# A change to a kernel

A Trainium2 kernel in Tile. Each change is traced through the code before it is run; then its result is given, and at the end why.

## The inputs

The reference program's inputs, by name, type and shape:

~~~text
L0_attn_hidden_states: float32 [8, 2048, 256]
L0_attn_W_in: float32 [256, 1288]
L0_attn_conv_w: float32 [768, 4]
L0_attn_conv_b: float32 [768]
L0_attn_dt_bias: float32 [8]
L0_attn_A_log: float32 [8]
L0_attn_D: float32 [8]
L0_attn_norm_w: float32 [512]
L0_attn_W_out: float32 [512, 256]
L0_ffn_gate_w: float32 [256, 8]
L0_ffn_gate_b: float32 [8]
L0_ffn_expert_w: float32 [8, 256, 256]
L0_ffn_expert_b: float32 [8, 256]
L0_c: float32 [8, 256]
L0_wmod: float32 [256, 1536]
~~~

## The kernel

This version passes the check below.

~~~python
import heapq
from contextlib import ExitStack
import concourse.bass as bass
import concourse.tile as tile
from concourse import mybir
from concourse.bass import ts
from concourse.masks import make_identity, make_upper_triangular
from concourse._compat import with_exitstack
F32 = mybir.dt.float32
AF = mybir.ActivationFunctionType
ALU = mybir.AluOpType
AX = mybir.AxisListType
P = 128
D_STATE = 128
D_CONV = 4
HEADDIM = 64
THRESHOLD = 0.1
EPS = 1e-5
GATE_MIN = 0.25
@with_exitstack
def kernel_body(
    ctx: ExitStack,
    tc: tile.TileContext,
    x: bass.AP,
    w_in: bass.AP,
    conv_w: bass.AP,
    conv_b: bass.AP,
    dt_bias: bass.AP,
    a_log: bass.AP,
    d_skip: bass.AP,
    norm_w: bass.AP,
    w_out: bass.AP,
    gate_w: bass.AP,
    gate_b: bass.AP,
    expert_w: bass.AP,
    expert_b: bass.AP,
    cond: bass.AP,
    wmod: bass.AP,
    out: bass.AP,
):
    nc = tc.nc
    B, L, DM = x.shape
    NPROJ = w_in.shape[1]
    DI = w_out.shape[0]
    NH = dt_bias.shape[0]
    NE = gate_w.shape[1]
    CD = conv_w.shape[0]
    KD = DM // P
    MI = DI // P
    MC = CD // P
    MB, MCC = MI, MI + 1
    T = 512
    NC = T // P
    NSB = L // T
    HALO = D_CONV - 1
    QD = P // NC
    assert NH <= QD and NH == 2 * MI and D_STATE == P and L % T == 0 and DI == NH * HEADDIM and DI <= 512 and CD == DI + 2 * P
    n_names = [0]
    def new(pool, shape, tag, bufs=None):
        n_names[0] += 1
        kw = {} if bufs is None else {"bufs": bufs}
        return pool.tile(shape, F32, tag=tag, name=f"{tag}_{n_names[0]}", **kw)
    const = ctx.enter_context(tc.tile_pool(name="const", bufs=1))
    psum = ctx.enter_context(tc.tile_pool(name="psum", bufs=1, space=bass.MemoryType.PSUM))
    N_BANKS = 8
    MOST = {"ex": 3, "pj": 2, "y": 2, "m": 4}
    ident = new(const, [P, P], "ident")
    make_identity(nc, ident)
    masks = new(const, [P, 2, P], "masks")
    ones, upper = masks[:, 0, :], masks[:, 1, :]
    nc.gpsimd.memset(ones, 1.0)
    make_upper_triangular(nc, upper, val=1.0, diag=True)
    neg_half = new(const, [P, NC], "neg_half")
    nc.gpsimd.memset(neg_half, -0.5)
    io = ctx.enter_context(tc.tile_pool(name="io", bufs=5))
    pb = ctx.enter_context(tc.tile_pool(name="per_batch", bufs=2))
    blk = ctx.enter_context(tc.tile_pool(name="block", bufs=2))
    chk = ctx.enter_context(tc.tile_pool(name="chunk", bufs=2))
    sml = ctx.enter_context(tc.tile_pool(name="small", bufs=2))
    dram = ctx.enter_context(tc.tile_pool(name="dram", bufs=2, space=bass.MemoryType.DRAM))
    order = [(b, s) for b in range(B) for s in range(NSB)]
    def load(b, s):
        xt = new(io, [P, NC, DM], "xt")
        nc.sync.dma_start(out=xt, in_=x[b, ts(s, T), :].rearrange("(c p) d -> p c d", p=P))
        return xt
    def columns(dst, src, first, count):
        nc.sync.dma_start(
            out=dst, in_=src[:, first : first + count].rearrange("(k p) n -> p k n", p=P)
        )
    cond_sb = new(sml, [B, DM], "cond_sb", bufs=1)
    nc.scalar.dma_start(out=cond_sb, in_=cond)
    nc.scalar.activation(cond_sb, cond_sb, AF.Silu)
    wpp = [new(blk, [P, KD, T], "ht1") for _ in range(2)]
    w_in_sb = new(const, [P, KD, NPROJ], "w_in_sb")
    wgate = new(const, [P, KD, 2, DM], "wgate")
    wo_n = new(const, [P, MI, DM], "wo_n")
    we_sb = new(const, [P, KD, NE, DM], "we_sb")
    conv_w_sb = new(const, [P, MC, D_CONV], "conv_w_sb")
    conv_b_sb = new(const, [P, MC], "conv_b_sb")
    norm_sb = new(const, [P, MI], "norm_sb")
    gate_w_sb = new(const, [P, KD, QD], "gate_w_sb")
    nc.gpsimd.memset(gate_w_sb, 0.0)
    d_ch = new(const, [P, MI], "d_ch")
    eb_sb = new(const, [P, NC, DM], "eb_sb")
    nc.gpsimd.memset(eb_sb, 0.0)
    heads = {name: new(const, [P, 1], name) for name in ("dt_bias", "a_log")}
    for t in heads.values():
        nc.gpsimd.memset(t, 0.0)
    heads["gate_b"] = new(const, [P, NE], "gate_b")
    w_dt = new(const, [P, KD, QD], "w_dt")
    nc.gpsimd.memset(w_dt, 0.0)
    a_neg = new(const, [P, 1], "a_neg")
    first_x = new(io, [P, NC, DM], "xt")
    for c in range(NC):
        nc.sync.dma_start(out=first_x[:, c, :], in_=x[0, ts(c, P), :])
    columns(wpp[0], wmod, 0, 2 * DM)
    columns(w_in_sb[:, :, DI:], w_in, DI, NPROJ - DI)
    with nc.allow_non_contiguous_dma(reason="small vectors, an element or a few per partition"):
        nc.sync.dma_start(out=conv_w_sb, in_=conv_w.rearrange("(m p) k -> p m k", p=P))
        nc.sync.dma_start(out=conv_b_sb, in_=conv_b.rearrange("(m p) -> p m", p=P))
        columns(w_in_sb[:, :, :DI], w_in, 0, DI)
        for name, v in (("dt_bias", dt_bias), ("a_log", a_log)):
            for c in range(NC):
                nc.sync.dma_start(
                    out=heads[name][c * QD : c * QD + NH, :], in_=v.unsqueeze(1)
                )
        for q in range(2):
            nc.sync.dma_start(
                out=d_ch[ts(q, HEADDIM), :],
                in_=d_skip.rearrange("(m q) -> q m", q=2)[q].partition_broadcast(HEADDIM),
            )
        second_x = load(*order[1])
        nc.sync.dma_start(out=norm_sb, in_=norm_w.rearrange("(m p) -> p m", p=P))
        nc.sync.dma_start(out=wo_n, in_=w_out.rearrange("(m p) o -> p m o", p=P))
        for g, part in enumerate((2, 5)):
            columns(wgate[:, :, g, :], wmod, part * DM, DM)
        columns(wpp[1], wmod, 3 * DM, 2 * DM)
        nc.sync.dma_start(
            out=gate_w_sb[:, :, :NE], in_=gate_w.rearrange("(k p) e -> p k e", p=P)
        )
    nc.sync.dma_start(out=heads["gate_b"], in_=gate_b.partition_broadcast(P))
    def expert_weights():
        for c in range(NC):
            nc.sync.dma_start(out=eb_sb[c * QD : c * QD + NE, c, :], in_=expert_b)
        for e in range(NE):
            nc.sync.dma_start(
                out=we_sb[:, :, e, :], in_=expert_w[e].rearrange("(k p) o -> p k o", p=P)
            )
            yield 2.0
    def head_weights():
        nc.gpsimd.tensor_copy(w_dt[:, :, :NH], w_in_sb[:, :, DI + CD : NPROJ])
        nc.scalar.activation(a_neg, heads["a_log"], AF.Exp)
        nc.gpsimd.tensor_scalar(a_neg, a_neg, -1.0, None, ALU.mult)
        yield
    events, clock, n_events = [], [0.0], [0]
    def at(time, stage):
        heapq.heappush(events, (time, n_events[0], stage))
        n_events[0] += 1
    def after(delay, stage):
        at(clock[0] + delay, stage)
    def run():
        while events:
            clock[0], _, stage = heapq.heappop(events)
            delay = next(stage, None)
            if delay is not None:
                after(delay, stage)
    free_at, holder = [-1e9 + i for i in range(N_BANKS)], [None] * N_BANKS
    bank_of = {}
    def take(use, count=1):
        while True:
            now = clock[0]
            idle = sorted((t, i) for i, t in enumerate(free_at) if t <= now)
            held = sum(h == use and t > now for h, t in zip(holder, free_at))
            if len(idle) >= count and held + count <= MOST[use]:
                break
            yield 0.2
        got = []
        for _, i in idle[:count]:
            free_at[i], holder[i] = 1e9, use
            got.append(new(psum, [P, 512], f"bank{i}"))
            bank_of[got[-1].tensor.name] = i
        return got[0] if count == 1 else got
    def give(ps):
        free_at[bank_of.pop(ps.tensor.name)] = clock[0] + READ_TIME
    def until(d, *steps):
        while any(step not in d for step in steps):
            yield 0.2
    info = [{} for _ in order]
    gated, carry = {}, {}
    def per_head(t):
        return t.unsqueeze(2).to_broadcast([P, NH, HEADDIM])
    def by_head(t):
        return t.rearrange("p (h d) -> p h d", d=HEADDIM)
    def over(t):
        return t.unsqueeze(2).to_broadcast([P, NC, NE])
    def fetch(n):
        info[n]["x"] = (first_x, second_x)[n] if n < 2 else load(*order[n])
        yield
    mod_pp = new(const, [P, 4, KD, B], "mod_pp")
    ct = new(const, [P, KD, B], "ct")
    def condition():
        for k in range(KD):
            ps = yield from take("m")
            nc.tensor.transpose(ps[:, :B], cond_sb[:, ts(k, P)], ident[:B, :B])
            nc.scalar.copy(ct[:, k, :], ps[:, :B])
            give(ps)
        yield from modulation(0, 30.0)
    def warm():
        ps = yield from take("m")
        yield 40.9
        for _ in range(WARM):
            nc.tensor.matmul(ps[:, :P], ones, upper, start=True, stop=True)
        give(ps)
    def modulation(half, later=1.0):
        ps = yield from take("m")
        for n in range(2):
            for d in range(KD):
                for k in range(KD):
                    nc.tensor.matmul(
                        ps[:, ts(n * KD + d, B)], wpp[half][:, k, n * DM + d * P :][:, :P],
                        ct[:, k, :], start=(k == 0), stop=(k == KD - 1),
                    )
        yield later
        for n in range(2):
            nc.vector.tensor_scalar(
                mod_pp[:, 2 * half + n], ps[:, ts(n, KD * B)].rearrange("p (d b) -> p d b", b=B),
                float(n), None, ALU.add,
            )
        give(ps)
    def output_weights():
        for m in range(MI):
            nc.gpsimd.tensor_scalar(
                wo_n[:, m, :], wo_n[:, m, :], norm_sb[:, m : m + 1], None, ALU.mult
            )
        yield
    def batch_gates(b):
        rows = new(pb, [P, KD, P], "rows", bufs=1)
        nc.vector.tensor_copy(rows, ct[:, :, b : b + 1].to_broadcast([P, KD, P]))
        yield 1.0
        ps = yield from take("m")
        for k in range(KD):
            nc.tensor.matmul(
                ps, rows[:, k, :], wgate[:, k].rearrange("p g n -> p (g n)"),
                start=(k == 0), stop=(k == KD - 1),
            )
        yield 2.5
        sign = new(pb, [P, 2 * DM], "sign", bufs=1)
        gates = new(pb, [P, 2, DM], "gates")
        gf = gates.rearrange("p g n -> p (g n)")
        nc.vector.tensor_scalar(sign, ps, 0.0, 2.0, ALU.is_ge, ALU.mult)
        nc.vector.tensor_scalar(gf, ps, -1.0, None, ALU.mult)
        nc.vector.scalar_tensor_tensor(gf, ps, GATE_MIN, gf, ALU.max, ALU.max)
        nc.vector.scalar_tensor_tensor(gf, sign, -1.0, gf, ALU.add, ALU.mult)
        give(ps)
        yield 3.0
        wo = new(pb, [P, MI, DM], "wo")
        nc.gpsimd.tensor_mul(wo, wo_n, gates[:, 0:1, :].to_broadcast([P, MI, DM]))
        gated[b] = wo, gates[:, 1:2, :]
    def inv_sqrt(res, src, scale):
        n = res.shape[1]
        nc.gpsimd.tensor_scalar(res, src, scale, EPS, ALU.mult, ALU.add)
        nc.gpsimd.tensor_tensor(res, res, neg_half[:, :n], ALU.pow)
    def statistics(src, mv, c):
        stats = new(sml, [P, 6], "stats")
        nc.vector.bn_stats(stats, src[:, c, :])
        nc.vector.bn_aggr(mv[:, c, :], stats)
    def modulated(src, mv, b, half, keep):
        rstd = new(sml, [P, NC], "rstd")
        inv_sqrt(rstd, mv[:, :, 1], 1.0)
        yield 3.0
        shift = new(sml, [P, NC], "shift")
        nc.vector.scalar_tensor_tensor(shift, mv[:, :, 0], -1.0, rstd, ALU.mult, ALU.mult)
        yield 1.5
        xn = new(blk, [P, NC, DM], "xn", bufs=1)
        for c in range(NC):
            nc.scalar.activation(
                xn[:, c, :], src[:, c, :], AF.Identity,
                bias=shift[:, c : c + 1], scale=rstd[:, c : c + 1],
            )
            yield 0.6
        yield 6.0
        ht = new(blk, [P, KD, T], f"ht{half}", bufs=1 + half)
        for d in range(KD):
            ps = yield from take("m")
            for c in range(NC):
                nc.tensor.transpose(ps[:, ts(c, P)], xn[:, c, ts(d, P)], ident)
            yield 1.0
            nc.scalar.activation(
                ht[:, d, :], ps, AF.Identity,
                bias=mod_pp[:, 2 * half, d, b : b + 1],
                scale=mod_pp[:, 2 * half + 1, d, b : b + 1],
            )
            give(ps)
            yield 0.8
        yield 1.0
        keep["ht", half] = ht
    def first_norm(n):
        b, s = order[n]
        d = info[n]
        yield from until(d, "x")
        mv = new(sml, [P, NC, 2], "mv0")
        for c in range(NC):
            statistics(d["x"], mv, c)
            yield 0.6
        yield from modulated(d["x"], mv, b, 0, d)
    def conv(n, m, ps):
        acc = info[n]["xbc"][:, m, :]
        nc.scalar.activation(
            acc, ps, AF.Identity,
            bias=conv_b_sb[:, m : m + 1], scale=conv_w_sb[:, m, HALO : HALO + 1],
        )
        nc.scalar.copy(info[n]["halo"][:, m, :], ps[:, T - HALO :])
        yield 1.1
        for k in range(HALO):
            ahead = HALO - k
            nc.vector.scalar_tensor_tensor(
                acc[:, ahead:], ps[:, : T - ahead], conv_w_sb[:, m, k : k + 1], acc[:, ahead:],
                ALU.mult, ALU.add,
            )
            if k == HALO - 1:
                give(ps)
                info[n]["conv", m] = True
            yield 0.75
    def conv_ahead(n):
        if order[n][1] == 0:
            return
        halo = info[n - 1]["halo"]
        def taps(k):
            return conv_w_sb[:, :, k : k + 1].to_broadcast([P, MC, HALO - k])
        fix = info[n]["fix"] = new(blk, [P, MC, HALO], "fix")
        nc.gpsimd.tensor_mul(fix, halo, taps(0))
        for k in range(1, HALO):
            part = new(sml, [P, MC, HALO], "fix_part")[:, :, : HALO - k]
            nc.gpsimd.tensor_mul(part, halo[:, :, k:], taps(k))
            nc.gpsimd.tensor_add(fix[:, :, : HALO - k], fix[:, :, : HALO - k], part)
            yield 0.8
        info[n]["fixed"] = True
    def project_xbc(n):
        d = info[n]
        yield from until(d, ("ht", 0))
        ht = d["ht", 0]
        after(5.0, conv_ahead(n))
        d["halo"] = new(blk, [P, MC, HALO], "halo")
        d["xbc"] = new(blk, [P, MC, T], "xbc")
        for m in range(MC):
            ps = yield from take("pj")
            for k in range(KD):
                nc.tensor.matmul(
                    ps, w_in_sb[:, k, DI + m * P : DI + (m + 1) * P], ht[:, k, :],
                    start=(k == 0), stop=(k == KD - 1),
                )
            after(2.0, conv(n, m, ps))
            if m == 0:
                after(1.9, steps_of_time(n))
            yield XBC_STEP
    def silu_xbc(n):
        d = info[n]
        yield from until(d, *(("conv", m) for m in range(MC)))
        xbc = d["xbc"]
        if order[n][1] > 0:
            yield from until(d, "fixed")
            nc.vector.tensor_add(xbc[:, :, :HALO], xbc[:, :, :HALO], info[n]["fix"])
            yield 0.4
        for m in range(0, MC, 2):
            nc.scalar.activation(xbc[:, m : m + 2, :], xbc[:, m : m + 2, :], AF.Silu)
            yield 2.0
        d["xbc_silu"] = True
    def silu_z(n, m, ps):
        nc.scalar.activation(info[n]["zs"][:, m, :], ps, AF.Silu)
        info[n]["z_silu", m] = True
        give(ps)
        yield
    def project_z(n):
        d = info[n]
        yield from until(d, "xbc")
        ht = d["ht", 0]
        d["zs"] = new(blk, [P, MI, T], "zs")
        for m in range(MI):
            ps = yield from take("pj")
            for k in range(KD):
                nc.tensor.matmul(
                    ps, w_in_sb[:, k, ts(m, P)], ht[:, k, :],
                    start=(k == 0), stop=(k == KD - 1),
                )
            after(2.2, silu_z(n, m, ps))
            yield Z_STEP
    def steps_of_time(n):
        d = info[n]
        ht = d["ht", 0]
        dt_ps = yield from take("m")
        for k in range(KD):
            for c in range(NC):
                nc.tensor.matmul(
                    dt_ps[ts(c, QD), :P], w_dt[:, k, :], ht[:, k, ts(c, P)],
                    start=(k == 0), stop=(k == KD - 1), skip_group_check=True,
                )
        yield 1.0
        dtv = new(sml, [P, P], "dtv", bufs=1)
        e = new(sml, [P, P], "sp_e", bufs=1)
        u = new(sml, [P, P], "sp_u", bufs=1)
        ln = new(sml, [P, P], "sp_l", bufs=1)
        dt = new(sml, [P, P], "dt", bufs=1)
        nc.vector.tensor_scalar(dtv, dt_ps[:, :P], heads["dt_bias"], None, ALU.add)
        give(dt_ps)
        nc.vector.scalar_tensor_tensor(e, dtv, -1.0, dtv, ALU.mult, ALU.min)
        yield 0.6
        nc.scalar.activation(e, e, AF.Exp)
        yield 0.5
        nc.vector.tensor_scalar(u, e, 1.0, None, ALU.add)
        yield 0.3
        nc.scalar.activation(ln, u, AF.Ln)
        yield 1.8
        nc.vector.scalar_tensor_tensor(u, u, 1.0, e, ALU.subtract, ALU.subtract)
        nc.vector.scalar_tensor_tensor(dt, dtv, 0.0, ln, ALU.max, ALU.add)
        nc.vector.tensor_sub(dt, dt, u)
        cs = new(sml, [P, P], "cs", bufs=1)
        nc.vector.tensor_scalar(u, dt, a_neg, None, ALU.mult)
        nc.vector.tensor_tensor_scan(cs, ones, u, 0.0, ALU.mult, ALU.add)
        yield 4.0
        d["cs_d"] = new(dram, [P, P], "cs_d")
        nc.sync.dma_start(out=d["cs_d"], in_=cs)
        nc.scalar.activation(e, cs, AF.Exp, bias=cs[:, P - 1 : P], scale=-1.0)
        yield 7.0
        t_ps = yield from take("m")
        for i, t in enumerate((dt, cs, e)):
            nc.tensor.transpose(t_ps[:, ts(i, P)], t, ident)
        yield 1.0
        tok_major = d["tok"] = new(sml, [P, 3, NC, NH], "tok_major", bufs=3)
        turned = t_ps[:, : 3 * P].rearrange("p (n c q) -> p n c q", n=3, q=QD)
        nc.vector.tensor_copy(tok_major, turned[:, :, :, :NH])
        give(t_ps)
    def spread(n, c):
        yield from until(info[n], "cs_d")
        wide = info[n]["wide", c] = new(chk, [P, NH, P], "wide")
        nc.sync.dma_start(
            out=wide, in_=info[n]["cs_d"][c * QD : c * QD + NH, :].partition_broadcast(P)
        )
        yield
    def within(n, c):
        d = info[n]
        yield from until(d, "tok", ("wide", c))
        xbc, tok_major, wide = d["xbc"], d["tok"], d["wide", c]
        tok = ts(c, P)
        bt, ct_ = xbc[:, MB, tok], xbc[:, MCC, tok]
        w = new(chk, [P, NH, P], "w", bufs=3)
        for h in range(NH):
            nc.scalar.activation(
                w[:, h, :], wide[:, h, :], AF.Relu, bias=tok_major[:, 1, c, h : h + 1], scale=-1.0
            )
            if h % 4 == 3:
                yield 1.6
        yield from until(d, "xbc_silu")
        x_ps, b_ps = yield from take("m", 2)
        for m in range(MI):
            nc.tensor.transpose(x_ps[:, ts(m, P)], xbc[:, m, tok], ident)
        nc.tensor.transpose(b_ps[:, :P], bt, ident)
        nc.tensor.matmul(b_ps[:, P : 2 * P], bt, ct_, start=True, stop=True)
        nc.scalar.activation(wide, wide, AF.Exp)
        nc.scalar.activation(w, w, AF.Exp, scale=-1.0)
        yield 1.2
        xdt = new(chk, [P, DI], "xdt", bufs=3)
        nc.vector.tensor_tensor(
            by_head(xdt), by_head(x_ps[:, :DI]), per_head(tok_major[:, 0, c, :]), ALU.mult
        )
        both = new(chk, [P, 2, P], "both")
        nc.vector.tensor_mul(both, b_ps[:, : 2 * P].rearrange("p (n i) -> p n i", n=2), masks)
        bm, sm = both[:, 0, :], both[:, 1, :]
        give(x_ps)
        give(b_ps)
        last = s_of(n) == NSB - 1 and c == NC - 1
        yield 1.0
        if not last:
            xdec = new(chk, [P, DI], "xdec", bufs=1)
            nc.gpsimd.tensor_tensor(
                by_head(xdec), by_head(xdt), per_head(tok_major[:, 2, c, :]), ALU.mult
            )
        yield 0.6
        nc.vector.tensor_tensor(w, w, sm[:, None, :].to_broadcast([P, NH, P]), ALU.mult)
        yield 1.8
        cw = new(chk, [P, NH, P], "cw", bufs=3)
        nc.gpsimd.tensor_tensor(cw, wide, ct_[:, None, :].to_broadcast([P, NH, P]), ALU.mult)
        yield 2.0
        if c > 0:
            yield from until(d, ("state", c - 1))
        elif s_of(n) > 0:
            yield from until(info[n - 1], ("state", NC - 1))
        yield 3.5
        state = carry.get("state") if (s_of(n), c) != (0, 0) else None
        if not last:
            st_ps = yield from take("m")
            nc.tensor.matmul(st_ps[:, :DI], bm, xdec, start=True, stop=True)
            behind = new(blk, [P, DI], "state", bufs=4)
            if state is not None:
                nc.gpsimd.tensor_tensor(
                    by_head(behind), by_head(state), per_head(wide[:, :, P - 1]), ALU.mult
                )
            carry["state"] = behind
        d["state", c] = True
        d["parts", c] = [(xdt, w)] if state is None else [(xdt, w), (state, cw)]
        yield 1.5
        if not last:
            if state is None:
                nc.vector.tensor_copy(behind, st_ps[:, :DI])
            else:
                nc.vector.tensor_add(behind, st_ps[:, :DI], behind)
            give(st_ps)
        if c % 2:
            yield 1.5
            yield from outputs(n, c - 1)
    def outputs(n, first):
        d = info[n]
        xbc, g = d["xbc"], d["zs"]
        pair = yield from take("y", 2)
        for j, y_ps in enumerate(pair):
            parts = d["parts", first + j]
            for i, (lhs, rhs) in enumerate(parts):
                for h in range(NH):
                    m, q = divmod(h, 2)
                    nc.tensor.matmul(
                        y_ps[ts(q, HEADDIM), ts(m, P)], lhs[:, ts(h, HEADDIM)], rhs[:, h, :],
                        start=(i == 0 and m == 0), stop=(i == len(parts) - 1),
                        skip_group_check=True,
                    )
        yield from until(d, *(("z_silu", m) for m in range(MI)))
        for j, y_ps in enumerate(pair):
            c = first + j
            tok = ts(c, P)
            yield 1.4
            y = y_ps.rearrange("p (m t) -> p m t", m=MI)
            for m in range(MI):
                nc.vector.scalar_tensor_tensor(
                    y[:, m, :], xbc[:, m, tok], d_ch[:, m : m + 1], y[:, m, :],
                    ALU.mult, ALU.add,
                )
            nc.vector.tensor_tensor(g[:, :, tok], y, g[:, :, tok], ALU.mult)
            give(y_ps)
            yield 1.8
            if c == 0:
                d["sqs"] = new(sml, [P, NC, P], "sqs", bufs=1)
            sq = new(chk, [P, MI, P], "sq", bufs=1)
            nc.scalar.activation(sq, g[:, :, tok], AF.Square)
            yield 0.8
            nc.gpsimd.tensor_add(sq[:, 0:2, :], sq[:, 0:2, :], sq[:, 2:4, :])
            nc.gpsimd.tensor_add(d["sqs"][:, c, :], sq[:, 0, :], sq[:, 1, :])
            d["y", c] = True
    def s_of(n):
        return order[n][1]
    def output(n):
        b, s = order[n]
        d = info[n]
        yield from until(d, *(("y", c) for c in range(NC)))
        wo = gated[b][0]
        yield 5.0
        s_ps = yield from take("m")
        for c in range(NC):
            nc.tensor.transpose(s_ps[:, ts(c, P)], d["sqs"][:, c, :], ident)
        yield 1.2
        ms = new(sml, [P, NC], "ms")
        nc.vector.tensor_reduce(ms, s_ps.rearrange("p (c t) -> p c t", c=NC), AX.X, ALU.add)
        give(s_ps)
        yield 0.9
        rs = new(sml, [P, NC], "rs")
        inv_sqrt(rs, ms, 1.0 / DI)
        yield 1.0
        d["mv"] = new(sml, [P, NC, 2], "mv1")
        for c in range(NC):
            o_ps = yield from take("m")
            for m in range(MI):
                nc.tensor.matmul(
                    o_ps[:, :DM], d["zs"][:, m, ts(c, P)], wo[:, m, :],
                    start=(m == 0), stop=(m == MI - 1),
                )
            after(2.2, residual(n, c, o_ps, rs))
            yield OUT_STEP
    def residual(n, c, o_ps, rs):
        x1 = info[n]["x"]
        nc.vector.scalar_tensor_tensor(
            x1[:, c, :], o_ps[:, :DM], rs[:, c : c + 1], x1[:, c, :], ALU.mult, ALU.add
        )
        give(o_ps)
        statistics(x1, info[n]["mv"], c)
        info[n]["x1", c] = True
        yield
    def gate_weights(n):
        b, s = order[n]
        d = info[n]
        yield from until(d, *(("x1", c) for c in range(NC)))
        yield from modulated(d["x"], d["mv"], b, 1, d)
        ht = d["ht", 1]
        yield 4.0
        lg_ps = yield from take("m")
        for k in range(KD):
            for c in range(NC):
                nc.tensor.matmul(
                    lg_ps[ts(c, QD), :P], gate_w_sb[:, k, :], ht[:, k, ts(c, P)],
                    start=(k == 0), stop=(k == KD - 1), skip_group_check=True,
                )
        yield 1.2
        head = new(sml, [P, P], "head", bufs=1)
        nc.scalar.copy(head, lg_ps[:, :P])
        yield 3.5
        nc.tensor.transpose(lg_ps[:, P : 2 * P], head, ident)
        yield 1.0
        lg = new(sml, [P, NC, NE], "lg")
        red = new(sml, [P, NC], "red")
        wsum = new(sml, [P, NC], "wsum")
        nc.vector.tensor_add(
            lg,
            lg_ps[:, P : 2 * P].rearrange("p (c q) -> p c q", q=QD)[:, :, :NE],
            heads["gate_b"][:, None, :].to_broadcast([P, NC, NE]),
        )
        give(lg_ps)
        nc.vector.tensor_reduce(red, lg, AX.X, ALU.max)
        nc.vector.tensor_sub(lg, lg, over(red))
        yield 1.5
        nc.scalar.activation(lg, lg, AF.Exp)
        yield 1.2
        nc.vector.tensor_reduce(red, lg, AX.X, ALU.add)
        nc.vector.reciprocal(red, red)
        nc.vector.tensor_mul(lg, lg, over(red))
        wt = d["wt"] = new(sml, [P, NC, QD], "wt")
        nc.gpsimd.memset(wt[:, :, NE:], 0.0)
        w = wt[:, :, :NE]
        nc.vector.scalar_tensor_tensor(w, lg, THRESHOLD, lg, ALU.is_ge, ALU.mult)
        nc.vector.tensor_reduce(wsum, w, AX.X, ALU.add)
        nc.vector.scalar_tensor_tensor(wsum, wsum, 0.0, wsum, ALU.is_equal, ALU.add)
        nc.vector.reciprocal(wsum, wsum)
        nc.vector.tensor_mul(w, w, over(wsum))
        yield 8.0
        wt_ps = yield from take("m")
        nc.tensor.transpose(wt_ps[:, :P], wt.rearrange("p c q -> p (c q)"), ident)
        yield 1.0
        d["wtt"] = new(sml, [P, P], "wtt")
        nc.scalar.copy(d["wtt"], wt_ps[:, :P])
        give(wt_ps)
    def weighted(n, c, e, ps, res):
        wt = info[n]["wt"]
        per = 512 // DM
        for q in range(per):
            nc.vector.scalar_tensor_tensor(
                res, ps[:, ts(q, DM)], wt[:, c, e + q : e + q + 1], res, ALU.mult, ALU.add
            )
            if q == per - 1:
                give(ps)
            yield 0.5
        if e + per == NE:
            b, s = order[n]
            nc.gpsimd.tensor_mul(res, res, gated[b][1][:, 0, :])
            x1 = info[n]["x"]
            nc.gpsimd.tensor_add(x1[:, c, :], x1[:, c, :], res)
            if c == NC - 1:
                yield 1.5
                nc.sync.dma_start(
                    out=out[b, ts(s, T), :].rearrange("(c p) d -> p c d", p=P), in_=x1
                )
    def experts(n):
        d = info[n]
        yield from until(d, "wtt")
        ht, wtt = d["ht", 1], d["wtt"]
        per = 512 // DM
        res = new(blk, [P, NC, DM], "res")
        half = P // 2
        pair = yield from take("m", 2)
        for j in range(2):
            for q, b_ps in enumerate(pair):
                rows = ts(q, half)
                nc.tensor.matmul(
                    b_ps[:, ts(j, DM)], wtt[rows, :], eb_sb[rows, 2 * q + j, :],
                    start=True, stop=True,
                )
        yield 1.2
        for q, b_ps in enumerate(pair):
            nc.scalar.copy(res[:, 2 * q : 2 * q + 2, :].rearrange("p c o -> p (c o)"), b_ps)
            give(b_ps)
            yield 0.6
        for c in range(NC):
            for e in range(0, NE, per):
                ps = yield from take("ex")
                for k in range(KD):
                    nc.tensor.matmul(
                        ps, ht[:, k, ts(c, P)],
                        we_sb[:, k, e : e + per, :].rearrange("p e o -> p (e o)"),
                        start=(k == 0), stop=(k == KD - 1),
                    )
                after(2.2, weighted(n, c, e, ps, res[:, c, :]))
                yield PERIOD / NC / (NE // per)
    READ_TIME = 4.5
    WARM = 15
    PERIOD, XBC_STEP, Z_STEP, OUT_STEP = 70.0, 6.0, 3.5, 4.4
    STARTS = (
        (fetch, -20.0), (first_norm, -9.0), (project_xbc, 11.5), (project_z, 42.0),
        (silu_xbc, 47.5), (output, 128.0), (gate_weights, 156.0), (experts, 198.0),
    )
    at(-30.0, condition())
    at(-30.0, warm())
    at(12.0, head_weights())
    at(60.0, expert_weights())
    at(20.0, output_weights())
    at(30.0, modulation(1))
    for n in range(len(order)):
        start = n * PERIOD
        for stage, delay in STARTS:
            at(start + delay, stage(n))
        if order[n][1] == 0:
            at(start + 40.0, batch_gates(order[n][0]))
        for c in range(NC):
            at(start + c * PERIOD / NC + 44.0, spread(n, c))
            at(start + c * PERIOD / NC + 54.0, within(n, c))
    run()
_INS = [
    "L0_attn_hidden_states", "L0_attn_W_in", "L0_attn_conv_w", "L0_attn_conv_b",
    "L0_attn_dt_bias", "L0_attn_A_log", "L0_attn_D", "L0_attn_norm_w", "L0_attn_W_out",
    "L0_ffn_gate_w", "L0_ffn_gate_b", "L0_ffn_expert_w", "L0_ffn_expert_b", "L0_c", "L0_wmod",
]
def kernel(**inputs):
    import numpy as _np
    import concourse.bacc as _bacc
    import concourse.tile as _tile
    from concourse import mybir as _mybir
    from concourse.bass_utils import run_bass_kernel_spmd as _run
    nc = _bacc.Bacc("TRN2", target_bir_lowering=False, num_devices=1)
    arrays, args = {}, []
    for name in _INS:
        a = _np.ascontiguousarray(inputs[name])
        arrays[f"in_{name}_dram"] = a
        args.append(
            nc.dram_tensor(
                f"in_{name}_dram", a.shape, _mybir.dt.from_np(a.dtype), kind="ExternalInput"
            ).ap()
        )
    shape = inputs[_INS[0]].shape
    args.append(nc.dram_tensor("out_0_dram", shape, F32, kind="ExternalOutput").ap())
    with _tile.TileContext(nc) as tc:
        kernel_body(tc, *args)
    r = _run(nc, [arrays], core_ids=[0])
    return r.results[0]["out_0_dram"]
~~~

## The check

Each version is built for the chip and then run in the instruction-level simulator with its race detector on. The run must end, and the outputs must be finite and agree with the reference within bounds. A version can fail by a data race, a semaphore race, a deadlock, NaN or inf, wrong values, a read of memory that it has not written, or a refusal by the build. The simulator fills memory that was never written with NaN and refuses most reads of bytes that still belong to an earlier tile. Tile gives a tile its slot at its first write; tiles of one tag take their slots in the order in which the code first writes them, while other ready work may be reordered; a deadlock over slots is found when the kernel is built.

## Change 1, to the kernel above

~~~diff
--- before.py
+++ after.py
@@ -7,6 +7,7 @@
 from concourse.masks import make_identity, make_upper_triangular
 from concourse._compat import with_exitstack
 F32 = mybir.dt.float32
+U16 = mybir.dt.uint16
 AF = mybir.ActivationFunctionType
 ALU = mybir.AluOpType
 AX = mybir.AxisListType
@@ -56,10 +57,10 @@
     QD = P // NC
     assert NH <= QD and NH == 2 * MI and D_STATE == P and L % T == 0 and DI == NH * HEADDIM and DI <= 512 and CD == DI + 2 * P
     n_names = [0]
-    def new(pool, shape, tag, bufs=None):
+    def new(pool, shape, tag, bufs=None, dtype=F32):
         n_names[0] += 1
         kw = {} if bufs is None else {"bufs": bufs}
-        return pool.tile(shape, F32, tag=tag, name=f"{tag}_{n_names[0]}", **kw)
+        return pool.tile(shape, dtype, tag=tag, name=f"{tag}_{n_names[0]}", **kw)
     const = ctx.enter_context(tc.tile_pool(name="const", bufs=1))
     psum = ctx.enter_context(tc.tile_pool(name="psum", bufs=1, space=bass.MemoryType.PSUM))
     N_BANKS = 8
@@ -264,35 +265,58 @@
         stats = new(sml, [P, 6], "stats")
         nc.vector.bn_stats(stats, src[:, c, :])
         nc.vector.bn_aggr(mv[:, c, :], stats)
-    def modulated(src, mv, b, half, keep):
+    def split(xn, turned, c):
+        halves = new(blk, [P, 2, DM], "halves", bufs=3, dtype=U16)
+        nc.gpsimd.tensor_copy(halves, xn.bitcast(U16).rearrange("p (d n) -> p n d", n=2))
+        yield 1.2
+        nc.sync.dma_start(out=turned[ts(c, P)], in_=halves)
+    def modulated(src, mv, b, half, keep, first=False):
         rstd = new(sml, [P, NC], "rstd")
         inv_sqrt(rstd, mv[:, :, 1], 1.0)
         yield 3.0
         shift = new(sml, [P, NC], "shift")
         nc.vector.scalar_tensor_tensor(shift, mv[:, :, 0], -1.0, rstd, ALU.mult, ALU.mult)
         yield 1.5
-        xn = new(blk, [P, NC, DM], "xn", bufs=1)
+        ht = new(blk, [P, KD, T], f"ht{half}", bufs=1 + half)
+        if first:
+            banks = yield from take("m", KD)
+        else:
+            turned = new(dram, [T, 2, DM], "turned", dtype=U16)
         for c in range(NC):
+            xn = new(blk, [P, DM], "xn")
             nc.scalar.activation(
-                xn[:, c, :], src[:, c, :], AF.Identity,
-                bias=shift[:, c : c + 1], scale=rstd[:, c : c + 1],
+                xn, src[:, c, :], AF.Identity, bias=shift[:, c : c + 1], scale=rstd[:, c : c + 1]
             )
             yield 0.6
-        yield 6.0
-        ht = new(blk, [P, KD, T], f"ht{half}", bufs=1 + half)
-        for d in range(KD):
-            ps = yield from take("m")
-            for c in range(NC):
-                nc.tensor.transpose(ps[:, ts(c, P)], xn[:, c, ts(d, P)], ident)
+            if first:
+                for d, ps in enumerate(banks):
+                    nc.tensor.transpose(ps[:, ts(c, P)], xn[:, ts(d, P)], ident)
+            else:
+                after(0.5, split(xn, turned, c))
+        if first:
             yield 1.0
-            nc.scalar.activation(
-                ht[:, d, :], ps, AF.Identity,
-                bias=mod_pp[:, 2 * half, d, b : b + 1],
-                scale=mod_pp[:, 2 * half + 1, d, b : b + 1],
-            )
-            give(ps)
-            yield 0.8
-        yield 1.0
+            for d, ps in enumerate(banks):
+                nc.scalar.activation(
+                    ht[:, d, :], ps, AF.Identity,
+                    bias=mod_pp[:, 2 * half, d, b : b + 1],
+                    scale=mod_pp[:, 2 * half + 1, d, b : b + 1],
+                )
+                give(ps)
+                yield 0.8
+        else:
+            yield 4.5
+            nc.sync.dma_start(
+                out=ht.bitcast(U16), in_=turned.rearrange("t n d -> (t n) d"), transpose=True
+            )
+            yield TURN_TIME
+            for d in range(KD):
+                nc.scalar.activation(
+                    ht[:, d, :], ht[:, d, :], AF.Identity,
+                    bias=mod_pp[:, 2 * half, d, b : b + 1],
+                    scale=mod_pp[:, 2 * half + 1, d, b : b + 1],
+                )
+                yield 0.8
+            yield 1.0
         keep["ht", half] = ht
     def first_norm(n):
         b, s = order[n]
@@ -302,7 +326,7 @@
         for c in range(NC):
             statistics(d["x"], mv, c)
             yield 0.6
-        yield from modulated(d["x"], mv, b, 0, d)
+        yield from modulated(d["x"], mv, b, 0, d, n == 0)
     def conv(n, m, ps):
         acc = info[n]["xbc"][:, m, :]
         nc.scalar.activation(
@@ -685,11 +709,12 @@
                 after(2.2, weighted(n, c, e, ps, res[:, c, :]))
                 yield PERIOD / NC / (NE // per)
     READ_TIME = 4.5
+    TURN_TIME = 8.0
     WARM = 15
     PERIOD, XBC_STEP, Z_STEP, OUT_STEP = 70.0, 6.0, 3.5, 4.4
     STARTS = (
-        (fetch, -20.0), (first_norm, -9.0), (project_xbc, 11.5), (project_z, 42.0),
-        (silu_xbc, 47.5), (output, 128.0), (gate_weights, 156.0), (experts, 198.0),
+        (fetch, -30.0), (first_norm, -18.0), (project_xbc, 11.5), (project_z, 42.0),
+        (silu_xbc, 47.5), (output, 128.0), (gate_weights, 156.0), (experts, 206.0),
     )
     at(-30.0, condition())
     at(-30.0, warm())
~~~

### Trace

1. The hunks, in order.
- `U16` is added, and `new` gets a `dtype` argument.
- New stage `split`: tag `halves` (pool `block`, 3 slots, [128, 2, DM] uint16), a GpSimd copy, and a sync DMA into `turned`.
- `modulated`: gets a `first` flag. `xn` changes from one [P, NC, DM] slot to two [P, DM] slots. With `first`, KD "m" banks are taken at once. Otherwise DRAM tag `turned` ([T, 2, DM] uint16) and a transposing DMA into `ht` are used, and the ScalarE modulation runs in place. The `yield 6.0` is gone.
- `first_norm` passes `n == 0`.
- `TURN_TIME = 8.0`; `fetch` -20 to -30, `first_norm` -9 to -18, `experts` 198 to 206.

2. Layout of the half words. With DM = 256 (`per = 512 // DM`, and a [P, 512] bank holds `2 * DM` gate columns), KD = 2. `xn.bitcast(U16)` is [128, 512], and "p (d n) -> p n d" gives `halves[p, n, d]` = word 2d+n. `turned` as "(t n) d" is [1024, 256]. Its transpose is [256, 1024], and `ht.bitcast(U16)` is [128, 2, 1024]. If row k*128+p goes to (p, k), column 2t+n restores both halves of fp32 element t. Is the GpSimd copy exact? A uint16 is below 2^24, so an fp32 pass keeps it. The values close. The order in which the builder folds the 256 rows into (p, k) is not printed.

3. Legality of the transpose. The Trainium skill's DMA page asks for HWDGE, a 2-byte dtype, an SBUF destination and a partition dim that is a multiple of 16. The line uses `nc.sync`, uint16, SBUF, 1024 rows and 256 columns. The same page warns of two transposing streams in flight together. Every transpose here is issued by `nc.sync`, so there is one stream. The writes to `turned` and its read go through a Tile tile, so the DMA completions are waited for.

4. Slots of `xn` and `halves`. For c = 0 the `xn` slot is written, and `split` runs 0.5 later. c = 1 comes at +0.6, c = 2 at +1.2 and c = 3 at +1.8. The c = 2 write needs slot 0, whose reader `split(c=0)` was issued at +0.5, before it. c = 3 needs the reader issued at +1.1. Both readers come earlier in the code, so no cycle arises. `halves` of c = 3 is written at +2.3, and it needs the DMA of c = 0, issued at +1.7. The last `split` DMA comes at 1.8+0.5+1.2 = 3.5, while the transpose comes at 2.4+4.5 = 6.9. The source is therefore written before it in the code.

5. Slots of `ht` and `xt`. `ht0` has one slot. n = 1 starts at 52 and, with delays 2.4+4.5+2.4+4.5, writes it at 65.8. The last `ht0` read of n = 0 is in `project_z`, at about 42+3*3.5 = 52.5. `ht1` of n is written near 70n+170 and read until about 70n+272, while n+2 writes near 70n+310. `xt` n = 5 loads at 320; without waits for banks, the store of n = 0 is issued near 206+2.4+65.6+2.2+1+1.5, about 279. Space: `xn` goes from 4096 to 2048 bytes per partition and `halves` adds 3*1024, a growth of 1 KiB.

6. Banks on the `first` path. At clock -30, `condition` takes and gives a bank for k = 0 and for k = 1 without any yield. Each stays counted until -25.5. `modulation(0, 30.0)` then takes a third and `warm` a fourth, which equals `MOST["m"]` = 4, so neither is delayed. At the later take the first two have expired and 2 held + KD = 4 fits. The transposes write disjoint columns `ts(c, P)` of each bank and accumulate nothing, so the interleave over the two banks loses nothing.

7. Moved reads: `mod_pp`. Who writes its bytes before the first read? The only writer is in `modulation`: `nc.vector.tensor_scalar(mod_pp[:, 2 * half + n], ...)`, which follows `yield later`. For half 0, `later` is 30.0 and the stage reached that yield at clock -30. The write is therefore emitted at clock 0.

8. The clock of `first_norm(0)` by hand. `fetch(0)` runs at -30, so "x" is present at -18. Four statistics steps of 0.6 bring it to -15.6. `yield 3.0` brings -12.6 and `yield 1.5` brings -11.1. The two banks are free at once by step 6. Four steps of 0.6 bring -8.7 and `yield 1.0` brings -7.7. There this is emitted:
`nc.scalar.activation(ht[:, d, :], ps, ..., bias=mod_pp[:, 2 * half, d, b : b + 1], scale=...)`.
d = 0 comes at -7.7 and d = 1 at -6.9. Both precede clock 0.

9. Does anything hold the stage back? `modulated` contains no `until` on the modulation, and `first_norm` waits only on "x". `run()` pops events by time, so the emitted program has the reads of `mod_pp` ahead of every write to it. Tile derives dependencies from access history. A read with no earlier write gets no read-after-write edge; the later write is ordered as a write after the read. The intended value cannot reach the read.

10. Cross-check against the earlier clocks. -9 + 2.4 + 3 + 1.5 + 2.4 + 6 + 1 = 7.3 for the first activation, after the write at 0. The order hung on time alone, and both the start moved by -9 and the removed `yield 6.0` eat that 7.3 margin: 7.3 - 9 - 6 = -7.7, in agreement with step 8.

11. Other readers. For n = 1 the first modulation comes past 73, after the half 0 write at 0. Half 1 is written near 31 and read after 170. `ident`, `ones` and `neg_half` are written before `run()`. Only the n = 0 read is at fault.

12. Weighing. The layout, slots, banks and transpose stream show no failure in the printed lines. The `mod_pp` read ahead of its first write is certain, because emission order is fixed by the clock. Tile gives a slot at the first write, so the read concerns a tile holding nothing yet. It should be met as a read of never-written memory, before any NaN in an output is compared. A different label, NaN or a build refusal, is possible but less likely.

Verdict before the run: it reads memory that it has not written, or goes out of bounds (chance of passing: 3 in 100).

### Result

The version read memory that it had not written, or went out of bounds.

~~~text
RuntimeError: Attempt to read data for sbuf tensor mod_pp_24_145 (id: 29) accessed memory that's uninitialized
~~~

## Trying a fix

Steps 7 to 10 found this fault: the message names `mod_pp_24_145`, the tile of the `ht[:, d, :]` activation emitted at -7.7, ahead of the half 0 write at 0. This repair ties reader to writer by a flag; another start time would leave the order to the clock.

~~~diff
--- before.py
+++ after.py
@@ -199,4 +199,5 @@
         yield
     mod_pp = new(const, [P, 4, KD, B], "mod_pp")
+    mod_ready = {}
     ct = new(const, [P, KD, B], "ct")
     def condition():
@@ -228,4 +229,5 @@
                 float(n), None, ALU.add,
             )
+        mod_ready[half] = True
         give(ps)
     def output_weights():
@@ -294,4 +296,5 @@
             else:
                 after(0.5, split(xn, turned, c))
+        yield from until(mod_ready, half)
         if first:
             yield 1.0
~~~

`first_norm(0)` now polls from -8.7 to about 0.1 and emits its first activation near 1.1, after the write at 0. Its two banks stay held longer, yet count as free by about 6.5, before `warm` ends at 10.9 and `project_xbc` starts at 11.5. Later blocks find the flags set. The main risk is a fault hidden so far: the transposing DMA may fold its 256 rows into `ht` in another order, or the values may differ. Chance of passing: 80 in 100.

The patched version passed the check.

The run confirms that ordering the write ahead of the reads lets the version pass; the patched version was not run on a chip. The patch cures the fault. It gives up emitting the first activations before clock 0, and the two banks stay held for 8.8 more clock units. `head_weights` at 12.0 against `steps_of_time` at 13.4, which reads `w_dt`, still hangs on the clock alone.

## Why change 1 failed

The deciding rule comes from the code: `run()` emits by clock, and Tile, which traces dependencies over earlier accesses, can only order a later write after the read. In the passing kernel only the clock protected this read, at 7.3 against the write at 0. With the flag, the write precedes the read whatever the start times are. A chip would be harmed (not run): the program itself reads bias and scale before they are computed, so the first block gets leftover values.

The trace in hindsight. Steps 7 to 9 decided it, and their clocks recount correctly.

Step 4 is false: "`split` runs 0.5 later". `after(0.5, ...)` stands after `yield 0.6`, so the splits start at 1.1, 1.7, 2.3 and 2.9. Its "+1.7" for the DMA of c = 0 is 2.3, "+2.3" for the last `halves` write is 2.9, and "3.5" for the last DMA is 4.1. The closings survive: `xn` rewrites at 1.2 and 1.8 follow 1.1 and 1.7, and 4.1 precedes 6.9.

Step 5 puts the last `ht0` read of n = 0 at 52.5, which leaves out the waits for "pj" banks. The banks of `project_xbc` for m = 4 and m = 5 stay counted until 44.6 and 50.6, so the last `project_z` block comes near 58. That is still before 65.8, so its closing stands.

Step 2 left the builder's fold of the 256 rows open; the patched version keeps that transpose, which settles it for the simulator only.

To carry over. When a change moves a stage or alters a `yield` in a kernel emitted by clock, recompute the emission time of each affected read against the write whose value it needs, unless an `until` or the order within one stage ties them. An earlier write to the same tile, such as the memset of `w_dt`, does not supply that value.
